# A change to a kernel

A Trainium2 kernel in raw Bass. Each change is traced through the code before it is run; then its result is given, and at the end why.

## The inputs

From the reference program:

~~~python
kernel_name = 'mk_xattn_ffn_d2_seqx_r8_6f5bc6'
~~~

The reference program's inputs, by name, type and shape:

~~~text
x: float32 [4, 256, 256]
ctx_2048: float32 [4, 512, 256]
mask_BxS2_ik0: int32 [4, 512]
L0_xattn_Wq: float32 [256, 256]
L0_xattn_bq: float32 [256]
L0_xattn_Wk: float32 [256, 256]
L0_xattn_bk: float32 [256]
L0_xattn_Wv: float32 [256, 256]
L0_xattn_bv: float32 [256]
L0_xattn_Wo: float32 [256, 256]
L0_xattn_bo: float32 [256]
L0_xattn_ln_gamma: float32 [256]
L0_xattn_ln_beta: float32 [256]
L0_xattn_residual_scale: float32 []
L0_ffn_w_router: float32 [8, 256]
L0_ffn_wg: float32 [8, 640, 256]
L0_ffn_wu: float32 [8, 640, 256]
L0_ffn_wd: float32 [8, 256, 640]
L0_ffn_sg: float32 [2, 640, 256]
L0_ffn_su: float32 [2, 640, 256]
L0_ffn_sd: float32 [2, 256, 640]
L1_xattn_Wq: float32 [256, 256]
L1_xattn_bq: float32 [256]
L1_xattn_Wkv: float32 [256, 512]
L1_xattn_bkv: float32 [512]
L1_xattn_Wp: float32 [256, 256]
L1_xattn_bp: float32 [256]
L1_ffn_Wr: float32 [256, 8]
L1_ffn_Wg: float32 [8, 256, 176]
L1_ffn_Wu: float32 [8, 256, 176]
L1_ffn_Wd: float32 [8, 176, 256]
L1_ffn_Sg: float32 [256, 704]
L1_ffn_Su: float32 [256, 704]
L1_ffn_Sd: float32 [704, 256]
L1_ffn_Wsg: float32 [256, 1]
~~~

## The kernel

This version passes the check below. Parts that the changes do not touch are left out, as marked.

~~~python
from contextlib import ExitStack
import concourse.bass as bass
from concourse import mybir
F32 = mybir.dt.float32
F32R = mybir.dt.float32r
BF16 = mybir.dt.bfloat16
I32 = mybir.dt.int32
ALU = mybir.AluOpType
ACT = mybir.ActivationFunctionType
AX = mybir.AxisListType
P = 128
BATCH, SEQ, KEYS, D = 4, 256, 512, 256
H, HD = 16, 16
NT = BATCH * SEQ // P
NK = BATCH * KEYS // P
KT = KEYS // P
# ... lines 17 to 24 stand in the diff
NE = 8
CLIP = 50.0
class FeedForward:
    def __init__(self, name, width, steps, experts):
        self.name, self.width, self.steps, self.experts = name, width, steps, experts
FFN0 = FeedForward("f0", width=128, steps=5, experts=10)
# ... lines 31 to 37 stand in the diff
WCOLS = _at
CUT = WEIGHTS["kv1"][0]
ROWS = {n: i * D for i, n in enumerate(("bv0", "bo0", "gamma", "beta", "bq1", "bk1", "bv1", "bp1"))}
def warm_up(pe, bank, lhs, rhs, matmuls=10):
    for _ in range(matmuls):
        pe.matmul(bank, lhs, rhs, start=True, stop=True)
class Shared:
    pass
class Chain:
    def __init__(self, eng, sem):
        self.eng, self.sem, self.n = eng, sem, 0
    def __call__(self, ins):
        self.n += 1
        ins.then_inc(self.sem, 1)
        self.eng.wait_ge(self.sem, self.n)
def setup_block(nc, sh, dram, sem):
    with ExitStack() as ctx:
        weights_raw = ctx.enter_context(nc.sbuf_tensor("weights_raw", [P, WCOLS], F32))
# ... lines 56 to 62 stand in the diff
                sp.dma_start(sh.x[:, :, :], dram["x"]).then_inc(x_in, 16)
                sp.dma_start(weights_raw[:, 0:CUT], dram["weights"][:, 0:CUT]).then_inc(w0_in, 16)
                sp.dma_start(weights_raw[:, CUT:], dram["weights"][:, CUT:]).then_inc(w1_in, 16)
                sp.wait_ge(x_in, 16)
            @block.scalar
            def _(act):
                act.dma_start(mask_i[:, :], dram["mask"]).then_inc(small_in, 16)
                act.dma_start(sh.rows[:, :], dram["rows"].to_broadcast([P, len(ROWS) * D])).then_inc(small_in, 16)
# ... lines 71 to 78 stand in the diff
                                   base=0, pattern=[[-1, P]], channel_multiplier=1).then_inc(pool_set, 1)
                pool.wait_ge(pool_set, 2)
                pool.tensor_copy(sh.ident_bf[:, :], sh.ident[:, :]).then_inc(pool_set, 1)
                for e in range(NE):
                    pool.memset(sh.priority[:, e:e + 1], float(NE - e)).then_inc(pool_set, 1)
                pool.wait_ge(pool_set, 3 + NE)
            @block.vector
            def _(dve):
                step = Chain(dve, dve_set)
                for layer, lo, hi, arrived in ((0, 0, CUT, w0_in), (1, CUT, WCOLS, w1_in)):
                    dve.wait_ge(arrived, 16)
# ... lines 90 to 95 stand in the diff
                step(dve.tensor_scalar(sh.score_max[:, :, 0], mask_f[:, :], 8 * CLIP, -4 * CLIP, ALU.mult, ALU.add))
                step(dve.memset(sh.score_min[:, :], -4 * CLIP))
                step(dve.tensor_scalar(sh.rs[:, :], sh.rs[:, :], 0.0, 0.3, ALU.max, ALU.min))
                step(dve.tensor_scalar(sh.rs_bo[:, :], sh.rows[:, ROWS["bo0"]:ROWS["bo0"] + D], sh.rs[:, 0:1],
                                       None, ALU.mult))
                step(dve.tensor_scalar(sh.bq1_scaled[:, :], sh.rows[:, ROWS["bq1"]:ROWS["bq1"] + D],
                                       HD ** -0.5, None, ALU.mult))
def transpose_split_pe(pe, sh, source, banks, ready, done):
    for n in range(2 * C):
# ... lines 105 to 110 left out
def transpose_split_act(act, sh, banks, done, hi_ready):
    for n in range(2 * C):
        half, c = n // C, n % C
        act.wait_ge(done, n + 1)
        act.activation(sh.xt_hi[:, c, half * 512:(half + 1) * 512], banks[n][:, :], ACT.Copy).then_inc(hi_ready, 1)
def transpose_split_dve(dve, sh, banks, hi_ready, lo_ready):
    for n in range(2 * C):
        half, c = n // C, n % C
        cols = slice(half * 512, (half + 1) * 512)
        dve.wait_ge(hi_ready, n + 1)
        dve.tensor_tensor(sh.xt_lo[:, c, cols], banks[n][:, :], sh.xt_hi[:, c, cols].bitcast(F32),
                          ALU.subtract).then_inc(lo_ready, 1)
def three_pass(pe, out, lhs, rhs, start, stop, check=True):
    last = None
    for c in range(C):
        (l_hi, l_lo), (r_hi, r_lo) = lhs(c), rhs(c)
        for n, (a, b) in enumerate(((l_hi, r_hi), (l_hi, r_lo), (l_lo, r_hi))):
            last = pe.matmul(out, a, b, start=start and c == 0 and n == 0, stop=stop and c == C - 1 and n == 2,
                             skip_group_check=not check)
    return last
def weight(sh, name, c, lo=0, hi=None):
    at, cols = WEIGHTS[name]
    layer, at = (1, at - CUT) if at >= CUT else (0, at)
    a = at + c * cols + lo
    b = at + c * cols + (cols if hi is None else hi)
    return sh.w_hi[layer][:, a:b], sh.w_lo[layer][:, a:b]
def norm_dve(dve, step, source, stats, aggr, rstd, std_asked, std_ready):
    for t in range(NT):
        last = dve.bn_stats(stats[:, t, :], source[:, t, :])
# ... lines 140 to 145 left out
        last = dve.bn_aggr(aggr[:, t, :], stats[:, t, :])
# ... lines 147 to 157 left out
def norm_block(nc, sh, sem, tag, router=None):
    with ExitStack() as ctx:
        def sb(name, shape, dt=F32):
            return ctx.enter_context(nc.sbuf_tensor(f"{name}_{tag}", shape, dt))
# ... lines 162 to 166 left out
        turned, hi_ready, lo_ready = sem(f"turned_{tag}"), sem(f"hi_ready_{tag}"), sem(f"lo_ready_{tag}")
        dve_step, logits_ready = sem(f"dve_step_{tag}"), sem(f"logits_ready_{tag}")
        asked, answered = sem(f"exp_asked_{tag}"), sem(f"exp_ready_{tag}")
        if router:
            wide = NE + 2 if router == "r1" else NE
            scores, work = sb("scores", [P, NT, NE]), sb("work", [P, NT, NE])
# ... lines 173 to 175 left out
        with nc.Block() as block:
            @block.tensor
            def _(pe):
                transpose_split_pe(pe, sh, xn, banks, xn_ready, turned)
                if router:
                    pe.wait_ge(hi_ready, 2 * C)
                    pe.wait_ge(lo_ready, 2 * C)
                    for t in range(NT):
                        cols = slice(t * P, (t + 1) * P)
# ... lines 185 to 189 left out
            def _(act):
                norm_act(act, rstd, std_asked, std_ready)
                transpose_split_act(act, sh, banks, turned, hi_ready)
                if router:
                    act.wait_ge(asked, 1)
                    act.activation(scores[:, :, :], scores[:, :, :], ACT.Exp,
                                   scale=-1.0 if router == "r0" else 1.0).then_inc(answered, 1)
# ... lines 197 to 199 left out
            def _(dve):
                step = Chain(dve, dve_step)
                norm_dve(dve, step, sh.x, stats, aggr, rstd, std_asked, std_ready)
                for t in range(NT):
                    dve.tensor_scalar(xn[:, t, :], sh.x[:, t, :], aggr[:, t, 0:1], rstd[:, t:t + 1],
                                      ALU.subtract, ALU.mult).then_inc(xn_ready, 1)
# ... lines 206 to 212 left out
                if router == "r0":
                    dve.tensor_scalar(scores[:, :, :], logits[:, :, :], -87.0, None, ALU.max).then_inc(asked, 1)
# ... lines 215 to 217 left out
                else:
                    step(dve.tensor_reduce(best[:, :], logits[:, :, 0:NE], AX.X, ALU.max))
                    step(dve.tensor_scalar(gate[:, :], logits[:, :, NE], -87.0, None, ALU.max))
                    dve.tensor_tensor(scores[:, :, :], logits[:, :, 0:NE], over(best),
                                      ALU.subtract).then_inc(asked, 1)
# ... lines 223 to 243 left out
                if router == "r0":
                    step(dve.tensor_reduce(best[:, :], scores[:, :, :], AX.X, ALU.add))
                    step(dve.reciprocal(best[:, :], best[:, :]))
                    step(dve.tensor_tensor(sh.comb[:, :, 1:NE + 1, 0], scores[:, :, :], over(best), ALU.mult))
                    step(dve.memset(sh.comb[:, :, NE + 1:FFN0.experts + 1, 0], 1.0))
                else:
                    step(dve.tensor_copy(sh.comb[:, :, 1:NE + 1, 0], scores[:, :, :]))
                    shared = FFN1.experts - NE
                    step(dve.tensor_copy(sh.comb[:, :, NE + 1:FFN1.experts + 1, 0],
# ... lines 253 to 428 stand in the diff
            return ctx.enter_context(nc.sbuf_tensor(f"{n}_{tag}", shape, dt))
        stats, aggr, rstd = sb("stats", [P, NT, 6]), sb("aggr", [P, NT, 2]), sb("rstd", [P, NT])
        delta = sb("delta", [P, NT, D])
        banks = [ctx.enter_context(nc.psum_tensor(f"t_bank{n}_{tag}", [P, 512], F32)) for n in range(4)]
        outs = [ctx.enter_context(nc.psum_tensor(f"o_bank{n}_{tag}", [P, 512], F32)) for n in range(4)]
        ready, turned, hi_ready, lo_ready = (sem(f"{n}_{tag}") for n in ("ready", "turned", "hi_ready", "lo_ready"))
        out_done, dve_step = sem(f"out_done_{tag}"), sem(f"dve_step_{tag}")
        std_asked, std_ready = sem(f"std_asked_{tag}"), sem(f"std_ready_{tag}")
        with nc.Block() as block:
            @block.tensor
            def _(pe):
                transpose_split_pe(pe, sh, sh.heads, banks, ready, turned)
                for t in range(NT):
                    if t % 4 == 0:
                        pe.wait_ge(hi_ready, C * (t // 4 + 1))
                        pe.wait_ge(lo_ready, C * (t // 4 + 1))
                    cols = slice(t * P, (t + 1) * P)
# ... lines 446 to 456 left out
            def _(dve):
                dve.sem_inc(ready, 8)
# ... lines 459 to 479 left out
def ffn_block(nc, sh, dram, sem, ffn):
    w, S, E, tag = ffn.width, ffn.steps, ffn.experts, ffn.name
# ... lines 482 to 484 left out
    with ExitStack() as ctx:
        def sb(n, shape, dt=F32):
            return ctx.enter_context(nc.sbuf_tensor(f"{n}_{tag}", shape, dt))
# ... lines 488 to 505 left out
        zeroed, y_zeroed, pool_step = sem(f"zeroed_{tag}"), sem(f"y_zeroed_{tag}"), sem(f"pool_step_{tag}")
        pool_turn = sem(f"pool_turn_{tag}")
        with nc.Block() as block:
# ... lines 509 to 516 left out
            def _(pool):
# ... lines 518 to 522 left out
                with pool.Fori(0, E) as e:
                    for k in range(S):
# ... lines 525 to 527 left out
                        for part, (raw, hi, lo) in enumerate((
# ... lines 529 to 533 left out
                            ins = pool.tensor_tensor(lo, raw, hi.bitcast(F32), ALU.subtract)
# ... lines 535 to 613 left out
def keys1_block(nc, sh, dram, sem):
    with ExitStack() as ctx:
        def sb(n, shape, dt=F32):
            return ctx.enter_context(nc.sbuf_tensor(f"{n}_k1", shape, dt))
        KH = KT * H
        ctx_raw = sb("ctx_raw", [P, C, KEYS])
        ctx_hi, ctx_lo = sb("ctx_hi", [P, C, KEYS], F32R), sb("ctx_lo", [P, C, KEYS], F32R)
        keys, scaled, parts = sb("keys", [P, KH, HD]), sb("scaled", [P, KH, HD]), sb("parts", [P, KH, HD])
        scale, inverse = sb("scale", [P, KH]), sb("inverse", [P, KH])
        stage = sb("stage", [P, KH, 4, HD], BF16)
        values = sb("values", [P, NK, D])
# ... lines 625 to 628 left out
        ctx_in, ctx_hi_done, ctx_split = sem("ctx_in_k1"), sem("ctx_hi_k1"), sem("ctx_split_k1")
        kv_done, kv_read, dve_step = sem("kv_done"), sem("kv_read"), sem("dve_step_k1")
        stage_set = sem("stage_set")
        stage_done, turned, stacked = sem("stage_done_k1"), sem("turned_k1"), sem("stacked_k1")
        v_asked, v_answered, pool_turn = sem("v_asked"), sem("v_answered"), sem("pool_turn_k1")
# ... lines 634 to 729 left out
def queries1_block(nc, sh, sem):
    with ExitStack() as ctx:
        def sb(n, shape, dt=F32):
            return ctx.enter_context(nc.sbuf_tensor(f"{n}_q1", shape, dt))
        TH = NT * H
        queries = sh.heads[:, :, :].rearrange("p t (h d) -> p (t h) d", h=H)
        inverse = sb("inverse", [P, TH])
        stage = sb("stage", [P, TH, 4, HD], BF16)
        bank = [ctx.enter_context(nc.psum_tensor(f"q_bank{i}", [P, 512], F32)) for i in range(4)]
        turn = [ctx.enter_context(nc.psum_tensor(f"turn{i}_q1", [P, 8 * P], BF16)) for i in range(2)]
        q_done, staged, turned, stacked = sem("q_done"), sem("staged_q1"), sem("turned_q1"), sem("stacked_q1")
# ... lines 741 to 788 left out
def attention1_block(nc, sh, sem):
    HK = NK * P // 2
    KH = NK // 2
    HALVES = 2 * H
    LOOK, SCORE = 5, 2
    SLOTS = 4
    with ExitStack() as ctx:
        def sb(n, shape, dt=F32):
            return ctx.enter_context(nc.sbuf_tensor(f"{n}_a1", shape, dt))
        exps = [sb(f"exps{i}", [P, HK]) for i in range(2)]
        rounded = [sb(f"rounded{i}", [P, HK], BF16) for i in range(2)]
        turned = [sb(f"turned{i}", [P, HK], BF16) for i in range(4)]
# ... lines 801 to 807 left out
        score = [ctx.enter_context(nc.psum_tensor(f"score1_{i}", [P, HK], F32)) for i in range(2)]
# ... lines 809 to 811 left out
        score_done, exp_done, round_done = sem("score_done_a1"), sem("exp_done_a1"), sem("round_done")
        turn_done, copy_done, pv_done = sem("turn_done"), sem("copy_done"), sem("pv_done_a1")
        tile_read, init, top_done, fin_step = sem("tile_read"), sem("init_a1"), sem("top_done"), sem("fin_step")
# ... lines 815 to 819 left out
        with nc.Block() as block:
            @block.tensor
            def _(pe):
                def scores(bank, n):
                    h, c = n % HALVES // 2, n % 2
                    for j in range(HK // 512):
                        last = pe.matmul(bank[:, j * 512:(j + 1) * 512], queue[:, h, :],
                                         sh.k_stack[:, h // 2, c * HK + j * 512:c * HK + (j + 1) * 512],
                                         start=True, stop=True)
                    return last
                def weigh(n):
                    h, c = n % HALVES // 2, n % 2
                    for k in range(KH):
                        last = pe.matmul(out[:, h * HD:(h + 1) * HD], turned[n % 4][:, k * P:(k + 1) * P],
                                         sh.v_int[:, c * KH + k, h * HD:(h + 1) * HD],
                                         start=c == 0 and k == 0, stop=c == 1 and k == KH - 1,
                                         skip_group_check=True)
                    last.then_inc(pv_done, 1)
# ... lines 838 to 867 left out
            def _(pool):
                def fill(tile, k):
                    for i in range(2):
                        rows = slice(4 * HD * i, 4 * HD * i + 3 * HD)
                        pool.tensor_copy(queue[rows, k * HB + i:(k + 1) * HB:2, :],
                                         sh.q_stack[rows, bass.ds((tile * H + k * HB) // 2, HB // 2), :]).then_inc(
                            queue_ready, 1)
# ... lines 875 to 884 left out
            def _(act):
                def exp(t, n):
# ... lines 887 to 893 left out
                    slot = (t + n // HALVES) % 2
                    act.activation(exps[c][:, :], score[c][:, :], ACT.Exp, bias=offset[:, h % SLOTS, :],
                                   scale=sh.q_scale[:, tile_of(t, n) * H + h, :],
# ... lines 897 to 906 left out
            def _(dve):
# ... lines 908 to 918 left out
                def finish(slot, tile, steps, tiles):
                    own = sums[:, slot, :, 0].rearrange("p (h c) -> p h c", c=2)
                    heads = sh.heads[:, tile, :].rearrange("p (h d) -> p h d", h=H)
                    dve.tensor_reduce(total[:, :], own, AX.X, ALU.add).then_inc(fin_step, 1)
                    dve.tensor_copy(raw[:, :, :], out[:, :].rearrange("p (h d) -> p h d", h=H)).then_inc(tile_read, 1)
                    dve.wait_ge(fin_step, steps + 1)
                    dve.reciprocal(total[:, :], total[:, :]).then_inc(fin_step, 1)
                    dve.wait_ge(fin_step, steps + 2)
                    dve.wait_ge(tile_read, tiles)
                    dve.tensor_tensor(raw[:, :, :], raw[:, :, :],
                                      total[:, :].unsqueeze(2).to_broadcast([P, H, HD]), ALU.mult).then_inc(fin_step, 1)
                    dve.wait_ge(fin_step, steps + 3)
                    dve.tensor_tensor(heads, raw[:, :, :], sh.v_scale[:, :].rearrange("p (h d) -> p h d", h=H),
                                      ALU.mult).then_inc(fin_step, 1)
                dve.memset(sums[:, :, :, :], 1.0).then_inc(init, 1)
                dve.memset(turned[3][:, :], 0.0).then_inc(init, 1)
                dve.wait_ge(init, 2)
                for v in range(LOOK):
                    reduce(0, v)
                with dve.Fori(0, NT) as t:
                    for n in range(HALVES):
                        dve.wait_ge(exp_done, t * HALVES + n + 1)
                        dve.tensor_scalar(rounded[n % 2][:, :], exps[n % 2][:, :], MAGIC, -MAGIC, ALU.add,
                                          ALU.add).then_inc(round_done, 1)
                        reduce(t, n + LOOK)
                        if n == 1:
                            dve.wait_ge(pv_done, t * HALVES + 1)
                            finish((t + 1) % 2, (t + NT - 1) % NT, 4 * t, t + 1)
                dve.wait_ge(pv_done, NT * HALVES + 1)
                finish((NT + 1) % 2, NT - 1, 4 * NT, NT + 1)
                dve.wait_ge(fin_step, 4 * NT + 4)
def store_block(nc, sh, out, sem):
    stored = sem("stored")
    with nc.Block() as block:
        @block.sync
        def _(sp):
            sp.dma_start(out, sh.x[:, :, :]).then_inc(stored, 16)
            sp.wait_ge(stored, 16)
def build_program(nc, dram, out):
    with ExitStack() as ctx:
        def sb(name, shape, dt=F32):
            return ctx.enter_context(nc.sbuf_tensor(name, shape, dt))
        def sem(name):
            return ctx.enter_context(nc.semaphore(name))
        sh = Shared()
        sh.x, sh.heads = sb("x", [P, NT, D]), sb("heads", [P, NT, D])
        w1_hi, w1_lo = sb("w1_hi", [P, WCOLS - CUT], F32R), sb("w1_lo", [P, WCOLS - CUT], F32R)
# ... lines 966 to 972 stand in the diff
        with ExitStack() as first:
# ... lines 974 to 979 stand in the diff
            project_block(nc, sh, sem, "o0", "o0")
            norm_block(nc, sh, sem, "n1", "r0")
        ffn_block(nc, sh, dram, sem, FFN0)
        norm_block(nc, sh, sem, "n2")
        with ExitStack() as second:
            def sb2(name, shape, dt=F32):
                return second.enter_context(nc.sbuf_tensor(name, shape, dt))
            sh.k_stack = sb2("k_stack", [P, H // 2, NK * P], BF16)
            sh.v_int, sh.v_scale = sb2("v_int", [P, NK, D], BF16), sb2("v_scale", [P, D])
            keys1_block(nc, sh, dram, sem)
            sh.q_stack = sb2("q_stack", [P, NT * H // 2, P], BF16)
            sh.q_scale, sh.q_scale_neg = sb2("q_scale", [P, NT * H, 1]), sb2("q_scale_neg", [P, NT * H, 1])
            queries1_block(nc, sh, sem)
            attention1_block(nc, sh, sem)
        project_block(nc, sh, sem, "p1", "p1")
        norm_block(nc, sh, sem, "n3", "r1")
        ffn_block(nc, sh, dram, sem, FFN1)
# ... lines 997 to 1006 stand in the diff
    return gu, down.reshape(n, width, D)
def _layout(np, a):
    T = {"x": a["x"].reshape(BATCH * SEQ, D)}
    T["ctx"] = a["ctx_2048"].transpose(0, 2, 1).reshape(BATCH, C, P, KEYS).transpose(0, 2, 1, 3)
    T["mask"] = a["mask_BxS2_ik0"].reshape(NK, P).T
# ... lines 1012 to 1026 stand in the diff
             for g, u, d in zip(*(a[k] for k in n))]
    T["gu_f0"], T["d_f0"] = (np.concatenate([s[i] for s in slots]) for i in range(2))
    slots = [_slots(np, g, u, d, FFN1.width) for g, u, d in zip(a["L1_ffn_Wg"], a["L1_ffn_Wu"], a["L1_ffn_Wd"])]
    slots.append(_slots(np, a["L1_ffn_Sg"], a["L1_ffn_Su"], a["L1_ffn_Sd"], FFN1.width))
    T["gu_f1"], T["d_f1"] = (np.concatenate([s[i] for s in slots]) for i in range(2))
    return {k: np.ascontiguousarray(v) for k, v in T.items()}
def kernel(**inputs):
    import numpy as np
    import concourse.bacc as bacc
# ... lines 1036 to 1038 left out
    dram = {k: nc.dram_tensor(f"in_{k}", v.shape, mybir.dt.from_np(v.dtype), kind="ExternalInput").ap()
# ... lines 1040 to 1045 left out
~~~

## The check

Each version is built for the chip and then run in the instruction-level simulator with its race detector on. The run must end, and the outputs must be finite and agree with the reference within bounds. A version can fail by a data race, a semaphore race, a deadlock, NaN or inf, wrong values, a read of memory that it has not written, or a refusal by the build. The simulator fills memory that was never written with NaN and refuses most reads of bytes that still belong to an earlier tile.

## Change 1, to the kernel above

~~~diff
--- before.py
+++ after.py
@@ -17,8 +17,6 @@
 QT = SEQ // P
 C = D // P
 ROW = 32
-G = P // ROW
-JG = H // G
 EPS = 1e-5
 MAGIC = 1.5 * 2.0 ** 23
 LN255 = 5.541263545158426
@@ -31,7 +29,7 @@
 FFN1 = FeedForward("f1", width=88, steps=2, experts=12)
 WEIGHTS = {}
 _at = 0
-for _name, _cols in (("q0", JG * P), ("k0", JG * P), ("v0", D), ("o0", D), ("r0", NE),
+for _name, _cols in (("q0", D), ("k0", D), ("v0", D), ("o0", D), ("r0", NE),
                      ("kv1", 2 * D), ("q1", D), ("p1", D), ("r1", NE + 2)):
     WEIGHTS[_name] = (_at, _cols)
     _at += C * _cols
@@ -56,7 +54,8 @@
         mask_i = ctx.enter_context(nc.sbuf_tensor("mask_i", [P, NK], I32))
         mask_f = ctx.enter_context(nc.sbuf_tensor("mask_f", [P, NK], F32))
         x_in, w0_in, w1_in, small_in = sem("x_in"), sem("w0_in"), sem("w1_in"), sem("small_in")
-        w_hi, pool_set, dve_set = sem("w_hi"), sem("pool_set"), sem("dve_set")
+        w0_split, wq_set, expanded = sem("w0_split"), sem("wq_set"), sem("expanded")
+        pool_set, dve_set = sem("pool_set"), sem("dve_set")
         with nc.Block() as block:
             @block.sync
             def _(sp):
@@ -71,8 +70,28 @@
                 act.dma_start(sh.rs[:, :], dram["rs"].to_broadcast([P, 1])).then_inc(small_in, 16)
                 act.dma_start(sh.bias_q0[:, :], dram["bq0"]).then_inc(small_in, 16)
                 act.dma_start(sh.bias_k0[:, :], dram["bk0"]).then_inc(small_in, 16)
+                act.wait_ge(w0_split, 1)
+                act.wait_ge(wq_set, 2)
+                for name, flat, wide in (("k0", sh.w_hi, sh.wk_hi), ("k0", sh.w_lo, sh.wk_lo),
+                                         ("q0", sh.w_hi, sh.wq_hi), ("q0", sh.w_lo, sh.wq_lo)):
+                    for c in range(C):
+                        at = WEIGHTS[name][0] + c * D
+                        src = flat[0][:, at:at + D].bitcast(F32)
+                        if name == "k0":
+                            act.activation(wide[:, c, :, :].rearrange("p k (s d) -> p k s d", d=ROW),
+                                           src.rearrange("p (k d) -> p k d", d=ROW).unsqueeze(2).to_broadcast(
+                                               [P, H // 2, P // ROW, ROW]), ACT.Copy).then_inc(expanded, 1)
+                        else:
+                            for i in range(2):
+                                act.activation(
+                                    wide[:, c, i:H:2, :].rearrange("p k (s i d) -> p k s i d", i=2, d=HD)[:, :, :, i, :],
+                                    src.rearrange("p (k i d) -> p k i d", i=2, d=HD)[:, :, i, :].unsqueeze(
+                                        2).to_broadcast([P, H // 2, P // ROW, HD]), ACT.Copy).then_inc(expanded, 1)
+                act.wait_ge(expanded, 6 * C)
             @block.gpsimd
             def _(pool):
+                pool.memset(sh.wq_hi[:, :, :, :].bitcast(F32), 0.0).then_inc(wq_set, 1)
+                pool.memset(sh.wq_lo[:, :, :, :].bitcast(F32), 0.0).then_inc(wq_set, 1)
                 pool.memset(sh.ident[:, :], 0.0).then_inc(pool_set, 1)
                 pool.wait_ge(pool_set, 1)
                 pool.affine_select(out=sh.ident[:, :], in_=sh.ident[:, :], compare_op=ALU.not_equal, fill=1.0,
@@ -90,6 +109,8 @@
                     step(dve.tensor_copy(sh.w_hi[layer][:, :], weights_raw[:, lo:hi]))
                     step(dve.tensor_tensor(sh.w_lo[layer][:, :], weights_raw[:, lo:hi],
                                            sh.w_hi[layer][:, :].bitcast(F32), ALU.subtract))
+                    if layer == 0:
+                        dve.sem_inc(w0_split, 1)
                 dve.wait_ge(small_in, 80)
                 step(dve.tensor_copy(mask_f[:, :], mask_i[:, :]))
                 step(dve.tensor_scalar(mask_f[:, :], mask_f[:, :], 0.5, None, ALU.is_gt))
@@ -253,176 +274,234 @@
                                          gate[:, :].unsqueeze(2).to_broadcast([P, NT, shared])))
 def attention0_block(nc, sh, dram, sem):
     W = QT * P
+    QUADS = H // 4
+    FILLS = 6
     with ExitStack() as ctx:
         def sb(name, shape, dt=F32):
             return ctx.enter_context(nc.sbuf_tensor(name, shape, dt))
         ctx_raw = sb("ctx_raw", [P, C, KEYS])
         ctx_hi, ctx_lo = sb("ctx_hi", [P, C, KEYS], F32R), sb("ctx_lo", [P, C, KEYS], F32R)
-        q_hi, q_lo = sb("q_hi", [P, JG, W], F32R), sb("q_lo", [P, JG, W], F32R)
-        k_hi, k_lo = sb("k_hi", [P, JG, KEYS], F32R), sb("k_lo", [P, JG, KEYS], F32R)
-        values = sb("values", [P, KT, H, HD + 1])
-        clipped = [sb(f"clipped{i}", [P, 2, 2, W]) for i in range(2)]
-        probs = [sb(f"probs{i}", [P, 2, 2, W]) for i in range(4)]
-        recip = sb("recip0", [P, QT, H])
+        queries = [sb(f"queries{i}", [P, 4, W], F32R) for i in range(2)]
+        keys = [sb(f"keys{i}", [P, 2, KEYS], F32R) for i in range(2)]
+        values = [sb(f"values{i}", [P, KT, 4, ROW]) for i in range(2)]
+        clipped = [sb(f"clipped{i}", [P, 4, W]) for i in range(2)]
+        probs = [sb(f"probs{i}", [P, 4, W]) for i in range(KT)]
+        outs, recip = sb("outs0", [P, W]), sb("recip0", [P, QT, 4])
         proj = [ctx.enter_context(nc.psum_tensor(f"proj{i}", [P, 512], F32)) for i in range(2)]
-        score = [ctx.enter_context(nc.psum_tensor(f"score0_{i}", [P, 2, 2, W], F32)) for i in range(2)]
-        out = [ctx.enter_context(nc.psum_tensor(f"out0_{i}", [P, 512], F32)) for i in range(QT)]
-        out_h = [o[:, 0:H * (HD + 1)].rearrange("p (h d) -> p h d", h=H) for o in out]
-        ctx_in, ctx_split = sem("ctx_in"), sem("ctx_split")
+        score = [ctx.enter_context(nc.psum_tensor(f"score0_{i}", [P, 4, W], F32)) for i in range(2)]
+        out = [ctx.enter_context(nc.psum_tensor(f"out0_{i}", [P, 512], F32)) for i in range(2)]
+        ctx_in, ctx_hi_done, ctx_split, ctx_turn = sem("ctx_in"), sem("ctx_hi_done"), sem("ctx_split"), sem("ctx_turn")
         proj_done, proj_hi, proj_free = sem("proj_done"), sem("proj_hi"), sem("proj_free")
-        qkv_ready, ones_set = sem("qkv_ready"), sem("ones_set")
         score_done, clip_done, exp_done, pv_done = sem("score_done"), sem("clip_done"), sem("exp_done"), sem("pv_done")
-        recip_done, heads_done = sem("recip_done"), sem("heads_done")
-        pool_step, pool_turn = sem("pool_step0"), sem("pool_turn0")
-        NP = 2 * JG + KT // 2
-        NU = (H // 2) * (KT // 2)
+        init, outs_done, recip_done = sem("init0"), sem("outs_done"), sem("recip_done")
+        def fills(group, n):
+            return n + 2 if isinstance(group, int) and group == 0 else FILLS * group + n + 1
         with nc.Block() as block:
             @block.sync
             def _(sp):
+                sp.dma_start(ctx_raw[:, :, :], dram["ctx"][0]).then_inc(ctx_in, 16)
                 with sp.Fori(0, BATCH) as b:
                     sp.wait_ge(ctx_split, b + 1)
-                    sp.dma_start(ctx_raw[:, :, :], dram["ctx"][b]).then_inc(ctx_in, 16)
+                    sp.dma_start(ctx_raw[:, :, :], dram["ctx"][(b + 1) % BATCH]).then_inc(ctx_in, 16)
             @block.gpsimd
             def _(pool):
-                pool.sem_inc(ctx_split, 1)
-                with pool.Fori(0, BATCH) as b:
-                    pool.wait_ge(ctx_in, 16 * b + 16)
-                    pool.wait_ge(proj_done, b * NP + 1)
-                    pool.sem_inc(pool_turn, 1)
+                def split(n):
                     pool.tensor_scalar(ctx_hi[:, :, :], ctx_raw[:, :, :], 1.0, 0.0, ALU.mult,
-                                       ALU.add).then_inc(pool_step, 1)
-                    pool.wait_ge(pool_step, b + 1)
+                                       ALU.add).then_inc(ctx_hi_done, 1)
+                    pool.wait_ge(ctx_hi_done, n + 1)
                     pool.tensor_tensor(ctx_lo[:, :, :], ctx_raw[:, :, :], ctx_hi[:, :, :].bitcast(F32),
                                        ALU.subtract).then_inc(ctx_split, 1)
+                pool.wait_ge(ctx_in, 16)
+                split(0)
+                with pool.Fori(0, BATCH) as b:
+                    pool.wait_ge(ctx_in, 16 * b + 32)
+                    pool.wait_ge(proj_done, FILLS * (QUADS * b + QUADS - 1) + 5)
+                    pool.sem_inc(ctx_turn, 1)
+                    split(b + 1)
             @block.tensor
             def _(pe):
+                def fill(group, n, quad, tokens):
+                    bank = proj[n % 2]
+                    if n < 2:
+                        for j in range(2):
+                            head = 4 * quad + 2 * n + j
+                            last = three_pass(
+                                pe, bank[:, j * W:(j + 1) * W],
+                                lambda c: (sh.wq_hi[:, c, head, :], sh.wq_lo[:, c, head, :]),
+                                lambda c: (sh.xt_hi[:, c, tokens], sh.xt_lo[:, c, tokens]), start=True, stop=True)
+                    elif n < 4:
+                        pair = 2 * quad + n - 2
+                        last = three_pass(
+                            pe, bank[:, :], lambda c: (sh.wk_hi[:, c, pair, :], sh.wk_lo[:, c, pair, :]),
+                            lambda c: (ctx_hi[:, c, :], ctx_lo[:, c, :]), start=True, stop=True)
+                    else:
+                        for kt in range(KT):
+                            rows = slice(kt * P, (kt + 1) * P)
+                            last = three_pass(
+                                pe, bank[:, kt * 4 * HD:(kt + 1) * 4 * HD],
+                                lambda c: (ctx_hi[:, c, rows], ctx_lo[:, c, rows]),
+                                lambda c: weight(sh, "v0", c, quad * 4 * HD, (quad + 1) * 4 * HD),
+                                start=True, stop=True)
+                    last.then_inc(proj_done, 1)
+                def scores(par, i):
+                    for h in range(4):
+                        last = pe.matmul(score[i % 2][:, h, :], keys[par][:, h // 2, i * P:(i + 1) * P],
+                                         queries[par][:, h, :], start=True, stop=True)
+                    last.then_inc(score_done, 1)
+                def weigh(group, par, i):
+                    pe.wait_ge(exp_done, 4 * group + i + 3)
+                    for h in range(4):
+                        last = pe.matmul(out[par][h * ROW:(h + 1) * ROW, 0:W], values[par][:, i, h, :],
+                                         probs[i][:, h, :], start=i == 0, stop=i == KT - 1, skip_group_check=True)
+                    last.then_inc(pv_done, 1)
+                def turn_outputs(group):
+                    pe.wait_ge(outs_done, group + 2)
+                    for t in range(QT):
+                        last = pe.transpose(proj[1][:, t * P:(t + 1) * P], outs[:, t * P:(t + 1) * P], sh.ident[:, :])
+                    last.then_inc(proj_done, 1)
                 pe.sem_inc(proj_done, 1)
-                pe.sem_inc(pv_done, 1)
+                pe.wait_ge(ctx_split, 1)
+                for n in range(5):
+                    if n >= 2:
+                        pe.wait_ge(proj_free, fills(0, n - 2))
+                    fill(0, n, 0, slice(0, W))
+                pe.wait_ge(init, 7)
                 with pe.Fori(0, BATCH) as b:
-                    n = 0
-                    for name, n_cols in (("q0", W), ("k0", KEYS)):
-                        if name == "k0":
-                            pe.wait_ge(ctx_split, b + 2)
-                        for jg in range(JG):
-                            if name == "q0":
-                                def rhs(c):
-                                    return (sh.xt_hi[:, c, bass.ds(b * W, W)], sh.xt_lo[:, c, bass.ds(b * W, W)])
+                    for g in range(QUADS):
+                        group, par = QUADS * b + g, g % 2
+                        quad = (g + 1) % QUADS
+                        if g < QUADS - 1:
+                            tokens = bass.ds(b * W, W)
+                        else:
+                            tokens = bass.ds(((b + 1) % BATCH) * W, W)
+                        for i in range(KT):
+                            if i == 0:
+                                pe.wait_ge(proj_free, FILLS * group + 4)
+                            pe.wait_ge(clip_done, 4 * group + i + 1)
+                            scores(par, i)
+                            if i == 2:
+                                if g == QUADS - 1:
+                                    pe.wait_ge(ctx_split, b + 2)
+                                pe.wait_ge(proj_free, FILLS * group + 5)
+                            pe.wait_ge(proj_free, FILLS * (group + 1) + i - 1)
+                            fill(group + 1, i, quad, tokens)
+                            if i < 2:
+                                weigh(group - 1, 1 - par, i + 2)
                             else:
-                                def rhs(c):
-                                    return ctx_hi[:, c, :], ctx_lo[:, c, :]
-                            pe.wait_ge(proj_free, b * NP + n + 1)
-                            three_pass(pe, proj[n % 2][:, 0:n_cols],
-                                       lambda c: weight(sh, name, c, jg * P, (jg + 1) * P), rhs,
-                                       start=True, stop=True).then_inc(proj_done, 1)
-                            n += 1
-                    for kp in range(KT // 2):
-                        pe.wait_ge(proj_free, b * NP + n + 1)
-                        for j in range(2):
-                            rows = slice((2 * kp + j) * P, (2 * kp + j + 1) * P)
-                            last = three_pass(pe, proj[n % 2][:, j * D:(j + 1) * D],
-                                              lambda c: (ctx_hi[:, c, rows], ctx_lo[:, c, rows]),
-                                              lambda c: weight(sh, "v0", c), start=True, stop=True)
-                        last.then_inc(proj_done, 1)
-                        n += 1
-                    pe.wait_ge(qkv_ready, (b + 1) * NP)
-                    def scores(u):
-                        hp, kp = u // (KT // 2), u % (KT // 2)
-                        if u >= 2:
-                            pe.wait_ge(clip_done, b * NU + u - 1)
-                        for i in range(2):
-                            jg, slot = (2 * hp + i) // G, (2 * hp + i) % G
-                            rows = slice(ROW * slot, ROW * slot + HD)
-                            for j in range(2):
-                                keys = slice((2 * kp + j) * P, (2 * kp + j + 1) * P)
-                                for m, (k, q) in enumerate(((k_hi, q_hi), (k_hi, q_lo), (k_lo, q_hi))):
-                                    last = pe.matmul(score[u % 2][:, i, j, :], k[rows, jg, keys], q[rows, jg, :],
-                                                     start=m == 0, stop=m == 2)
-                        last.then_inc(score_done, 1)
-                    def weigh(u):
-                        hp, kp = u // (KT // 2), u % (KT // 2)
-                        pe.wait_ge(exp_done, b * NU + u + 1)
-                        if u == 0:
-                            pe.wait_ge(heads_done, QT * b + 1)
-                        for j in range(2):
-                            for i in range(2):
-                                for t in range(QT):
-                                    last = pe.matmul(out_h[t][:, 2 * hp + i, :],
-                                                     probs[u % 4][:, j, i, t * P:(t + 1) * P],
-                                                     values[:, 2 * kp + j, 2 * hp + i, :],
-                                                     start=u == 0 and i == 0 and j == 0,
-                                                     stop=u == NU - 1 and i == 1 and j == 1, skip_group_check=True)
-                        last.then_inc(pv_done, 1)
-                    for u in range(NU + 2):
-                        if u < NU:
-                            scores(u)
-                        if u >= 2:
-                            weigh(u - 2)
+                                weigh(group, par, i - 2)
+                        pe.wait_ge(proj_free, FILLS * (group + 1) + 3)
+                        fill(group + 1, 4, quad, tokens)
+                        pe.wait_ge(proj_free, FILLS * (group + 1) + 4)
+                        turn_outputs(group - 1)
+                last = BATCH * QUADS - 1
+                weigh(last, last % 2, 2)
+                weigh(last, last % 2, 3)
+                pe.wait_ge(proj_free, FILLS * (last + 2))
+                turn_outputs(last)
             @block.scalar
             def _(act):
+                def high(group, par, n, quad):
+                    act.wait_ge(proj_done, fills(group, n))
+                    if n < 2:
+                        for j in range(2):
+                            head = 4 * quad + 2 * n + j
+                            ins = act.activation(queries[par][:, 2 * n + j, :], proj[n % 2][:, j * W:(j + 1) * W],
+                                                 ACT.Identity, bias=sh.bias_q0[:, head:head + 1])
+                    else:
+                        pair = 2 * quad + n - 2
+                        ins = act.activation(keys[par][:, n - 2, :], proj[n % 2][:, :], ACT.Identity,
+                                             bias=sh.bias_k0[:, pair:pair + 1])
+                    ins.then_inc(proj_hi, 1)
+                def copy_outputs(group, par):
+                    act.wait_ge(pv_done, 4 * group + 8)
+                    act.wait_ge(proj_done, FILLS * (group + 2))
+                    act.activation(outs[:, :], out[par][:, 0:W], ACT.Copy).then_inc(outs_done, 1)
+                for n in range(4):
+                    high(0, 0, n, 0)
                 with act.Fori(0, BATCH) as b:
-                    for n in range(2 * JG):
-                        act.wait_ge(proj_done, b * NP + n + 2)
-                        if n == 0:
-                            act.wait_ge(pv_done, b * NU + 1)
-                        dst, bias, cols = (q_hi, sh.bias_q0, W) if n < JG else (k_hi, sh.bias_k0, KEYS)
-                        act.activation(dst[:, n % JG, :], proj[n % 2][:, 0:cols], ACT.Identity,
-                                       bias=bias[:, n % JG:n % JG + 1]).then_inc(proj_hi, 1)
-                    for u in range(NU):
-                        act.wait_ge(clip_done, b * NU + u + 1)
-                        if u >= 4:
-                            act.wait_ge(pv_done, b * NU + u - 2)
-                        act.activation(probs[u % 4][:, :, :, :], clipped[u % 2][:, :, :, :], ACT.Exp,
-                                       scale=HD ** -0.5).then_inc(exp_done, 1)
+                    for g in range(QUADS):
+                        group, par = QUADS * b + g, g % 2
+                        for i in range(KT):
+                            high(group + 1, 1 - par, i, (g + 1) % QUADS)
+                            if i == 2:
+                                copy_outputs(group - 1, 1 - par)
+                            act.wait_ge(clip_done, 4 * group + i + 3)
+                            act.wait_ge(pv_done, 4 * group + i + 1)
+                            act.activation(probs[i][:, :, :], clipped[i % 2][:, :, :], ACT.Exp,
+                                           scale=HD ** -0.5).then_inc(exp_done, 1)
+                last = BATCH * QUADS - 1
+                copy_outputs(last, last % 2)
             @block.vector
             def _(dve):
-                dve.memset(values[:, :, :, HD:HD + 1], 1.0).then_inc(ones_set, 1)
-                dve.wait_ge(ones_set, 1)
-                dve.sem_inc(proj_free, 2)
-                dve.sem_inc(heads_done, 1)
+                def low(group, par, n, quad):
+                    if n < 4:
+                        dve.wait_ge(proj_hi, 4 * group + n + 1)
+                    if n < 2:
+                        rows = slice(2 * ROW, 4 * ROW)
+                        for j in range(2):
+                            head, dst = 4 * quad + 2 * n + j, queries[par][rows, 2 * n + j, :]
+                            ins = dve.scalar_tensor_tensor(
+                                out=dst, in0=proj[n % 2][rows, j * W:(j + 1) * W],
+                                scalar=sh.bias_q0[rows, head:head + 1], in1=dst.bitcast(F32),
+                                op0=ALU.add, op1=ALU.subtract)
+                    elif n < 4:
+                        pair = 2 * quad + n - 2
+                        for slot in (1, 3):
+                            rows = slice(slot * ROW, (slot + 1) * ROW)
+                            dst = keys[par][rows, n - 2, :]
+                            ins = dve.scalar_tensor_tensor(
+                                out=dst, in0=proj[n % 2][rows, :], scalar=sh.bias_k0[rows, pair:pair + 1],
+                                in1=dst.bitcast(F32), op0=ALU.add, op1=ALU.subtract)
+                    else:
+                        dve.wait_ge(proj_done, fills(group, 4))
+                        at = ROWS["bv0"] + quad * 4 * HD
+                        bias = sh.rows[:, at:at + 4 * HD].rearrange("p (h d) -> p h d", h=4)
+                        ins = dve.tensor_tensor(
+                            values[par][:, :, :, 0:HD],
+                            proj[0][:, 0:KT * 4 * HD].rearrange("p (k h d) -> p k h d", k=KT, h=4),
+                            bias.unsqueeze(1).to_broadcast([P, KT, 4, HD]), ALU.add)
+                    ins.then_inc(proj_free, 1)
+                def finish(group, batch, quad, count):
+                    dve.wait_ge(proj_done, count)
+                    turned = proj[1][:, 0:QT * P].rearrange("p (t h d) -> p t h d", t=QT, h=4)
+                    dve.reciprocal(recip[:, :, :], turned[:, :, :, HD]).then_inc(recip_done, 1)
+                    dve.wait_ge(recip_done, group + 2)
+                    dve.tensor_tensor(
+                        sh.heads[:, bass.ds(batch * QT, QT), quad * 4 * HD:(quad + 1) * 4 * HD].rearrange(
+                            "p t (h d) -> p t h d", h=4),
+                        turned[:, :, :, 0:HD], recip[:, :, :].unsqueeze(3).to_broadcast([P, QT, 4, HD]),
+                        ALU.mult).then_inc(proj_free, 1)
+                for i in range(2):
+                    dve.memset(values[i][:, :, :, :], 0.0).then_inc(init, 1)
+                dve.memset(probs[2][:, :, :], 1.0).then_inc(init, 1)
+                dve.memset(probs[3][:, :, :], 1.0).then_inc(init, 1)
+                dve.memset(out[1][:, 0:W], 0.0).then_inc(init, 1)
+                dve.wait_ge(init, 5)
+                for i in range(2):
+                    dve.memset(values[i][:, :, :, HD:HD + 1], 1.0).then_inc(init, 1)
+                dve.wait_ge(init, 7)
+                dve.sem_inc(clip_done, 2)
+                dve.sem_inc(exp_done, 2)
+                dve.sem_inc(pv_done, 2)
+                dve.sem_inc(proj_free, 1)
+                for n in range(5):
+                    low(0, 0, n, 0)
                 with dve.Fori(0, BATCH) as b:
-                    for n in range(2 * JG):
-                        src, bias, cols = (q_hi, sh.bias_q0, W) if n < JG else (k_hi, sh.bias_k0, KEYS)
-                        dst = q_lo if n < JG else k_lo
-                        dve.wait_ge(proj_hi, b * 2 * JG + n + 1)
-                        ins = dve.scalar_tensor_tensor(out=dst[:, n % JG, :], in0=proj[n % 2][:, 0:cols],
-                                                       scalar=bias[:, n % JG:n % JG + 1],
-                                                       in1=src[:, n % JG, :].bitcast(F32),
-                                                       op0=ALU.add, op1=ALU.subtract)
-                        ins.then_inc(qkv_ready, 1)
-                        dve.wait_ge(qkv_ready, b * NP + n + 1)
-                        dve.sem_inc(proj_free, 1)
-                    for kp in range(KT // 2):
-                        n = 2 * JG + kp
-                        dve.wait_ge(proj_done, b * NP + n + 2)
-                        bias = sh.rows[:, ROWS["bv0"]:ROWS["bv0"] + D].rearrange("p (h d) -> p h d", h=H)
-                        for j in range(2):
-                            ins = dve.tensor_tensor(
-                                values[:, 2 * kp + j, :, 0:HD],
-                                proj[n % 2][:, j * D:(j + 1) * D].rearrange("p (h d) -> p h d", h=H),
-                                bias, ALU.add)
-                        ins.then_inc(qkv_ready, 1)
-                        dve.wait_ge(qkv_ready, b * NP + n + 1)
-                        dve.sem_inc(proj_free, 1)
-                    for u in range(NU):
-                        kp = u % (KT // 2)
-                        dve.wait_ge(score_done, b * NU + u + 1)
-                        if u >= 2:
-                            dve.wait_ge(exp_done, b * NU + u - 1)
-                        for j in range(2):
-                            ins = dve.tensor_scalar(clipped[u % 2][:, j, :, :], score[u % 2][:, :, j, :],
-                                                    sh.score_max[:, b * KT + 2 * kp + j, :], sh.score_min[:, 0:1],
-                                                    ALU.min, ALU.max)
-                        ins.then_inc(clip_done, 1)
-                    dve.wait_ge(pv_done, (b + 1) * NU + 1)
-                    for t in range(QT):
-                        dve.reciprocal(recip[:, t, :], out_h[t][:, :, HD]).then_inc(recip_done, 1)
-                    dve.wait_ge(recip_done, QT * b + QT)
-                    for t in range(QT):
-                        dve.tensor_tensor(
-                            sh.heads[:, b * QT + t, :].rearrange("p (h d) -> p h d", h=H),
-                            out_h[t][:, :, 0:HD],
-                            recip[:, t, :].unsqueeze(2).to_broadcast([P, H, HD]), ALU.mult).then_inc(heads_done, 1)
-                    dve.wait_ge(heads_done, QT * b + QT + 1)
+                    for g in range(QUADS):
+                        group, par = QUADS * b + g, g % 2
+                        for i in range(KT):
+                            dve.wait_ge(score_done, 4 * group + i + 1)
+                            dve.wait_ge(exp_done, 4 * group + i + 1)
+                            dve.tensor_scalar(clipped[i % 2][:, :, :], score[i % 2][:, :, :],
+                                              sh.score_max[:, b * KT + i, :], sh.score_min[:, 0:1],
+                                              ALU.min, ALU.max).then_inc(clip_done, 1)
+                            low(group + 1, 1 - par, i, (g + 1) % QUADS)
+                        low(group + 1, 1 - par, 4, (g + 1) % QUADS)
+                        batch = b if g else (b + BATCH - 1) % BATCH
+                        finish(group - 1, batch, (g - 1) % QUADS, FILLS * (group + 2))
+                last = BATCH * QUADS - 1
+                finish(last, BATCH - 1, QUADS - 1, FILLS * (last + 2) + 1)
+                dve.wait_ge(proj_free, FILLS * (last + 2) + 1)
 def project_block(nc, sh, sem, tag, name):
     with ExitStack() as ctx:
         def sb(n, shape, dt=F32):
@@ -966,7 +1045,7 @@
         sh.xt_hi, sh.xt_lo = sb("xt_hi", [P, C, NT * P], F32R), sb("xt_lo", [P, C, NT * P], F32R)
         sh.rows, sh.rs, sh.rs_bo = sb("rows", [P, len(ROWS) * D]), sb("rs", [P, 1]), sb("rs_bo", [P, D])
         sh.bq1_scaled = sb("bq1_scaled", [P, D])
-        sh.bias_q0, sh.bias_k0 = sb("bias_q0", [P, JG]), sb("bias_k0", [P, JG])
+        sh.bias_q0, sh.bias_k0 = sb("bias_q0", [P, H]), sb("bias_k0", [P, H // 2])
         sh.score_max, sh.score_min = sb("score_max", [P, NK, 1]), sb("score_min", [P, 1])
         sh.ident, sh.ident_bf, sh.priority = sb("ident", [P, P]), sb("ident_bf", [P, P], BF16), sb("priority", [P, NE])
         sh.comb = sb("comb", [P, NT, FFN1.experts + 1, 1])
@@ -974,6 +1053,9 @@
             w0_hi = first.enter_context(nc.sbuf_tensor("w0_hi", [P, CUT], F32R))
             w0_lo = first.enter_context(nc.sbuf_tensor("w0_lo", [P, CUT], F32R))
             sh.w_hi, sh.w_lo = (w0_hi, w1_hi), (w0_lo, w1_lo)
+            sh.wq_hi, sh.wq_lo, sh.wk_hi, sh.wk_lo = (
+                first.enter_context(nc.sbuf_tensor(n, [P, C, heads, P], F32R))
+                for n, heads in (("wq_hi", H), ("wq_lo", H), ("wk_hi", H // 2), ("wk_lo", H // 2)))
             setup_block(nc, sh, dram, sem)
             norm_block(nc, sh, sem, "n0")
             attention0_block(nc, sh, dram, sem)
@@ -997,10 +1079,6 @@
         store_block(nc, sh, out, sem)
 def _chunked(np, w):
     return w.reshape(C, P, -1).transpose(1, 0, 2).reshape(P, -1)
-def _padded_heads(np, w):
-    out = np.zeros(w.shape[:-1] + (H, ROW), w.dtype)
-    out[..., :HD] = w.reshape(w.shape[:-1] + (H, HD))
-    return out.reshape(w.shape[:-1] + (H * ROW,))
 def _slots(np, gate, up, down, width):
     n = gate.shape[1] // width
     gu = np.stack([gate, up]).reshape(2, C, P, n, width).transpose(3, 2, 0, 1, 4).reshape(n, P, 2 * C * width)
@@ -1012,15 +1090,18 @@
     r1 = np.zeros((D, NE + 2), a["L1_ffn_Wr"].dtype)
     r1[:, :NE], r1[:, NE:NE + 1] = a["L1_ffn_Wr"], a["L1_ffn_Wsg"]
     parts = {
-        "q0": _padded_heads(np, a["L0_xattn_Wq"].T), "k0": _padded_heads(np, a["L0_xattn_Wk"].T),
+        "q0": a["L0_xattn_Wq"].T, "k0": a["L0_xattn_Wk"].T,
         "v0": a["L0_xattn_Wv"].T, "o0": a["L0_xattn_Wo"].T, "r0": a["L0_ffn_w_router"].T,
         "kv1": a["L1_xattn_Wkv"], "q1": a["L1_xattn_Wq"], "p1": a["L1_xattn_Wp"], "r1": r1,
     }
     T["weights"] = np.concatenate([_chunked(np, parts[n]) for n in WEIGHTS], axis=1)
     T["rows"] = np.concatenate([a["L0_xattn_bv"], a["L0_xattn_bo"], a["L0_xattn_ln_gamma"], a["L0_xattn_ln_beta"],
                                 a["L1_xattn_bq"], a["L1_xattn_bkv"], a["L1_xattn_bp"]])[None, :]
-    T["bq0"] = _padded_heads(np, a["L0_xattn_bq"]).reshape(JG, P).T
-    T["bk0"] = _padded_heads(np, a["L0_xattn_bk"]).reshape(JG, P).T
+    bq = np.zeros((H // 2, 2, P // ROW, 2, HD), a["L0_xattn_bq"].dtype)
+    for i in range(2):
+        bq[:, i, :, i, :] = a["L0_xattn_bq"].reshape(H // 2, 2, 1, HD)[:, i]
+    T["bq0"] = bq.reshape(H, P).T
+    T["bk0"] = np.tile(a["L0_xattn_bk"].reshape(H // 2, 1, 2 * HD), (1, P // ROW, 1)).reshape(H // 2, P).T
     T["rs"] = a["L0_xattn_residual_scale"].reshape(1, 1)
     slots = [_slots(np, g.T, u.T, d.T, FFN0.width) for n in (("L0_ffn_wg", "L0_ffn_wu", "L0_ffn_wd"),
                                                              ("L0_ffn_sg", "L0_ffn_su", "L0_ffn_sd"))
~~~

### Trace

1. Hunks in order.
 - Constants: `G` and `JG` go; "q0" and "k0" become D columns wide.
 - setup_block: semaphores `w0_split`, `wq_set`, `expanded`. ACT expands weights into `wk_*`/`wq_*`, Pool zeroes `wq_*`, and DVE signals `w0_split`.
 - attention0_block is rewritten: `queries`, `keys`, `values`, `clipped`, `probs`, `outs`, `recip`; PSUM `proj` x2, `score` x2, `out` x2; semaphores `proj_done/hi/free`, `clip_done`, `exp_done`, `pv_done`, `init`, `outs_done`, `recip_done`, `ctx_*`.
 - build_program: bias shapes [P, H] and [P, H//2]; four expanded weight tensors.
 - Host layout: `bq0` and `bk0` are retiled, and `_padded_heads` is removed.

2. Setup. ACT waits `w0_split` 1, which DVE raises only after `step(...)` has waited on the w_lo subtraction. It also waits `wq_set` 2, so both Pool memsets precede the overwrites. Increments of `expanded`: k0 gives 2 tensors x C = 4, q0 gives 2 x C x 2 = 8, total 12. `act.wait_ge(expanded, 6 * C)` is 12. The destination view of q0 has dims p, 8, 4, 16, and the source broadcast matches it. This closes.

3. PSUM capacity. `proj` takes 2 banks, each `score` of [P, 4, 256] fp32 takes 4 KiB or 2 banks (4 in all), and `out` takes 2. The total is 8 banks, which fits. Outputs at `out[par][h * ROW:...]` start at 0/32/64/96, which the Trainium skill's TensorE page names as the legal column tile starts.

4. Context loading. sp issues ctx 0, then at trip b waits `ctx_split` b+1 and loads the next. Pool waits 16*b+32 and then the V fill of the batch's last quad. At b=0 that wait is FILLS*3+5 = 23, and fill(3,4) counts 6*3+5 = 23. At b=3, sp reaches 80 and Pool waits 80. PE waits `ctx_split` b+2 before its first K fill. No two loads are in flight together. Closed.

5. Count of `proj_done`. `pe.sem_inc(proj_done, 1)` gives 1, and fill(0,n) gives n+2, so 6 after the prologue. Each trip adds five fills and one turn. fill(1,0) is 7 = 6*1+0+1, agreeing with `fills`. turn_outputs in trip `group` ends at 6*(group+2), as `finish` waits; the final turn gives 6*(last+2)+1. Consistent.

6. Offsets of the seeded counts. clip m gives count m+3, and scores m waits m+1, so clip m-2 has left the same score buffer. exp m gives m+3, and DVE's wait m+1 means exp m-2 has read `clipped`. weigh m gives pv_done m+5, and ACT's wait m+1 means weigh m-4 has freed `probs[i]`. copy_outputs waits 4*group+8, the count of weigh 4*group+3. Are the seeds ordered against PE's own increments of `pv_done`? PE must pass `proj_free` 4 first, which follows every DVE seed in DVE order. Closed by that wait.

7. Count of `proj_free`. `dve.sem_inc(proj_free, 1)` gives 1. Prologue `low(0, 0, n, 0)` gives n+2: low(0,0)=2, low(0,1)=3, low(0,2)=4, low(0,3)=5, low(0,4)=6. In trip `group`, low(group+1, i) gives 6*(group+1)+i+1 and `finish` gives 6*(group+2). For group 1 that is low(1,3)=10 and low(1,4)=11, so group g >= 1 has low(g,3)=6g+4 and low(g,4)=6g+5. Group 0 stands one higher, which is why `fills` carries a special case.

8. Do PE's loop waits carry that special case? At i=0 PE executes `pe.wait_ge(proj_free, FILLS * group + 4)`. At group 1 this is 10, exactly low(1,3), as needed: scores reads `keys[par][:, h // 2, ...]` for h=0..3, hence both key pairs. At group 0 it is 4, which is low(0,2). The second key pair, `keys[0][:, 1, :]`, is written by ACT in high(0,3) and amended by DVE in low(0,3), which raises 5.

9. Does another wait cover it? The prologue waits are `fills(0, n - 2)`: 2, 3 and 4 for n=2, 3, 4, none above 4. `pe.wait_ge(init, 7)` precedes the lows. `clip_done` needs 4*0+0+1 = 1, met by the seed of 2. PE never waits on `proj_hi`. So after fill(0,4), the h=2 and h=3 matmuls of scores(0,0) read `keys[0][:, 1, :]` with no order against ACT's write or DVE's rewrite. The engines have independent streams, as the Trainium skill's big-picture page states, so only a semaphore could order this.

10. Next wait of the same trip: `pe.wait_ge(proj_free, FILLS * (group + 1) + i - 1)` before fill(group+1, i). At group 1, i=0 it is 11 = low(1,4), the last reader of `proj[0]`. At group 0, i=0 it is 5 = low(0,3). But fill(0,4) put the V projection into `proj[4 % 2]` = `proj[0]`, and its reader low(0,4) raises 6. So fill(1,0) may write `proj[0]` once low(0,3) ends, just when DVE proceeds to low(0,4) and reads `proj[0][:, 0:KT * 4 * HD]`. If PE is already waiting, both start on the same count. The Trainium skill's PSUM page makes a TensorE write against a VectorE read of one bank and quadrant a collision.

11. Later waits in group 0. At i=1 the value is 6 = low(0,4), so `proj[1]` and `values[0]` are safe by then. At i=2 the extra wait of 5 is weaker than needed, but the following 7 covers it. At a middle trip, group 5, i=0: waits 34 = low(5,3) and 35 = low(5,4), both correct. At group 15: 94 and 95, also correct. The shortfall is limited to group 0.

12. Space and other operands. The new expanded weights cost 48 KiB per partition; the allocations seen sum to clearly below the 208 KiB. DVE's `scalar_tensor_tensor` has one PSUM tensor and one SBUF tensor at equal start partitions (64, or 32 and 96), which is legal. `queries` is read from all partitions, and ACT writes all 128 before DVE rewrites half. Biases match: `bq0` reshapes to [H, P] and is transposed to [P, H].

13. Weighing. Steps 8 to 10 give two unordered pairs in the first trip: PE reading `keys[0][:, 1, :]` against ACT/DVE writes, and PE writing `proj[0]` against DVE's read of V. Both come from the initial group counting one higher than the loop formula. Nothing earlier on the printed path fails. An early read could show up as unwritten bytes instead if PE outran ACT, but an unordered access holds on any timing. The forecast is a data race.

Verdict before the run: it fails with a data race (chance of passing: 5 in 100).

### Result

The version failed with a data race.

~~~text
RaceCondition: Single-core race (core 0)
READ(keys0) without proper synchronization with prior op WRITE(keys0) which is Activation instruction #28, but this READ is only synchronized with Activation instructions through #27.
Prior Instruction I-997 : ACT Activation wait:S[proj_done]>=5 out=[dt.float32r@keys0_set+512:[[1024, 128], [1, 512]]] in=[dt.float32@proj1_set:[[512, 128], [1, 512]], dt.float32@bias_k0_set+1:[[8, 128], [1, 1]], 1, 0] func=ActivationFunctionType.Identity  update:S[proj_hi]++1
Current Instruction I-371 :  PE Matmult out=[dt.float32@score0_0_set+512:[[1024, 128], [1, 256]]] in=[dt.float32r@queries0_set+512:[[1024, 128], [1, 256]], dt.float32r@keys0_set+512:[[1024, 128], [1, 128]]] start_tensor_calc=True stop_tensor_calc=True tile_size=(128, 128) tile_position=(0, 0) 
~~~

## Trying a fix

Step 8 found it: the prior `Activation`, writing `keys0_set+512` after `proj_done` 5, is high(0,3); the PE `Matmult` is `scores(0, 0)` at h=2. `proj_free` 4 covers only low(0,2). Step 10's `proj[0]` overwrite has the same off-by-one; PE needs count 6 before the loop.

~~~diff
--- before.py
+++ after.py
@@ -367,4 +367,5 @@
                     fill(0, n, 0, slice(0, W))
                 pe.wait_ge(init, 7)
+                pe.wait_ge(proj_free, FILLS)
                 with pe.Fori(0, BATCH) as b:
                     for g in range(QUADS):
~~~

Count 6 is low(0,4), so both group 0 pairs become ordered, and the waits of 4 and 5 in that trip are then already met. No increment changes. The new wait cannot deadlock: all five fills are issued before it, and their ACT and DVE work needs nothing from the loop. Increment 7 follows fill(1,0). Later counts agree when recounted, including 102 and 103. What remains is a fault hidden behind the first, in numbers or in the setup expansion. Chance of passing: 88 in 100.

The patched version passed the check.

The run confirms that the added wait removes the race on `keys0`; the patched version was not run on a chip. No run tested the `proj[0]` pair alone. The patch cures both but adds more order than needed: "PE needs count 6 before the loop" holds only for `fill(1, 0)`, while `scores(0, 0)` needs 5. Its overlap with `low(0, 4)` is given up. A wait for 5 before `scores(0, 0)` and a wait for 6 before `fill(1, 0)` would be enough.

## Why change 1 failed

The rule: at group 0 as well, each PE access in the loop to a buffer that another engine writes or reads in this block has to follow a wait whose count covers its producer or last reader there. There each `low(0, n)` stands one above the later formula. The seed of `proj_free` raises all counts alike; the difference arises because no `finish` increment stands between the lows of group 0 and those of group 1, while one stands between the lows of any two later groups. Before the change no such offset mattered to the scores: `pe.wait_ge(qkv_ready, (b + 1) * NP)` stood in front of them and counted every query, key and value result that DVE writes for the batch, and all batches were filled inside the loop by one formula.

A chip is exposed too: the overview page of the Trainium skill says the engines run in parallel and synchronize only through semaphores, so early timing could read `keys[0][:, 1, :]` before it is written. Not run.

The trace in hindsight. The decisive steps are 8 and 9: the message names exactly the key half and the matmul that they point to.

The second fault, in step 10, recounts correctly from the code. The message does not report it, and no run shows it alone; the patched version orders it with the same wait for 6. Step 11 was right that the shortfall stays in group 0.

The space claim in step 12, "clearly below the 208 KiB", was given without a sum; the allocations printed for `attention0_block`, with those held around it, come to about 181 KiB per partition, and the run shows the version was built.

To carry over. When a pipeline's first group is primed outside the loop and its semaphore counts do not follow the loop's formula, evaluate each consumer's wait formula at that first group, name the producer its value stands for, and where that is too early look for another wait that covers the access.
